# A change to a kernel

A Trainium2 kernel in raw Bass. Each change is traced through the code before it is run; then its result is given, and at the end why.

## The inputs

From the reference program:

~~~python
kernel_name = 'mk_macaron_d2_jaxref_r4_a1a2ec'
~~~

The reference program's inputs, by name, type and shape:

~~~text
L0_attn_x: float32 [8, 512, 256]
L0_attn_Wv: float32 [256, 256]
L0_attn_Wk: float32 [256, 256]
L0_attn_bk: float32 [256]
L0_attn_Wq: float32 [256, 256]
L0_attn_bq: float32 [256]
L0_attn_Wo: float32 [256, 256]
L0_ffn_w_gate: float32 [704, 256]
L0_ffn_w_up: float32 [704, 256]
L0_ffn_w_down: float32 [256, 704]
L1_attn_wq: float32 [256, 256]
L1_attn_aq: float32 [16, 256]
L1_attn_bq: float32 [256, 16]
L1_attn_wk: float32 [256, 256]
L1_attn_ak: float32 [16, 256]
L1_attn_bk: float32 [256, 16]
L1_attn_wv: float32 [256, 256]
L1_attn_av: float32 [16, 256]
L1_attn_bv: float32 [256, 16]
L1_attn_wo: float32 [256, 256]
L1_attn_ao: float32 [16, 256]
L1_attn_bo: float32 [256, 16]
L1_ffn_gamma_x: float32 [256]
L1_ffn_gamma_slot: float32 [256]
L1_ffn_slot_embeds: float32 [8, 128, 256]
L1_ffn_w1: float32 [256, 1024]
L1_ffn_w2: float32 [1024, 256]
~~~

## The kernel

This version passes the check below. Parts that the changes do not touch are left out, as marked.

~~~python
from contextlib import ExitStack
import numpy as np
import concourse.bass as bass
from concourse import mybir
B, T, D, P = 8, 512, 256, 128
NT = T // P
F, FC = 704, 6
FH = F // 2
NS, HID = 1024, 1024
NH, HD = 16, 16
# ... lines 11 to 17 stand in the diff
SLS, VA = 16.0, 16.0
# ... lines 19 to 53 left out
def at_a1(b):
    return AT["a1", b]
A1_GROUPS = [(t, j0, GROUP[t]) for t in range(NT) for j0 in range(0, 4, GROUP[t])]
NG = len(A1_GROUPS)
# ... lines 58 to 68 stand in the diff
A0_GROUPS = (((0,), P), ((1,), P), ((3, 2), 0))
def a0_columns(kb):
    return {0: (0, 0, 0), 1: (1, 0, 4 * P), 3: (2, 0, 7 * P), 2: (2, P, 8 * P)}[kb] + ((NT - kb) * P,)
# ... lines 72 to 78 stand in the diff
W_N = {k: i + 1 for i, k in enumerate(W_GROUPS)}
W_L = {k: i + 1 for i, k in enumerate(k for k in W_GROUPS if k[0] != "lora")}
# ... lines 81 to 109 left out
    def wait_ge(self, name, value):
        if value <= 0:
            return
        if self.notes is not None:
            self.notes.append(("wait", name, value))
        elif self.seen.get(name, 0) < value:
            self.eng.wait_ge(self.sems[name], value)
            self.seen[name] = value
    def tick(self):
        self.own += 1
        return self.own
# ... lines 121 to 123 left out
    def take(self, key, choice):
        if self.q.notes is not None:
            self.q.notes.append(("take", key, choice))
        else:
            for i in self.spots[key]:
                if i in self.free:
                    self.q.wait_ge(*self.free[i])
    def after(self, key, name, value):
        if self.q.notes is not None:
            self.q.notes.append(("after", key, name, value))
        else:
            for i in self.spots[key]:
                self.free[i] = (name, value)
# ... lines 137 to 142 left out
    def then_inc(self, sem, by=1):
        self.notes[-1][3:5] = [self.names[id(sem)], by]
# ... lines 145 to 153 left out
    def matmul(self, out, l, r, start, stop):
        n = self.each(out, 4 if l.dtype == mybir.dt.float32 else 1)
        tiles = 2 if l.shape[0] <= P // 2 else 1
        return self.note(max(25, n / 2.4 + 2.5) / tiles, None, n * l.shape[0] / P)
    def transpose(self, out, src, ident):
        return self.note(109 * src.shape[0] / P, None, 2 * src.shape[0])
    def activation(self, out, src, func, scale=1.0, bias=0.0, accum_out=None):
        plain = func in (mybir.ActivationFunctionType.Copy, mybir.ActivationFunctionType.Identity, mybir.ActivationFunctionType.Abs,
                         mybir.ActivationFunctionType.Square)
        rows = sum(not isinstance(z, (int, float)) for z in (scale, bias))
        return self.note((155 if accum_out is None else 345) + 100 * rows + self.each(out, 0.87), None if plain else func)
    def far(self, *aps):
        return any(z.name == "psum" for z in aps)
    def tensor_copy(self, out, src):
        return self.vec(out, 0.53 if not self.far(out, src) else 1.04, not self.far(out, src))
    def tensor_tensor(self, out, l, r, op):
        return self.note(900, port=True) if op == mybir.AluOpType.pow else self.vec(out, port=not self.far(out, l, r))
    def tensor_scalar(self, out, src, *args):
        return self.note(150 + self.each(out, 3.75)) if self.kind == "pool" else self.vec(out, 0.55, not self.far(out, src))
    def scalar_tensor_tensor(self, out, l, c, r, *args):
        return self.vec(out, port=not self.far(out, l, r))
# ... lines 175 to 182 left out
    def memset(self, out, *args):
        return self.vec(out)
    def dma_start_transpose(self, out, src):
        return self.note(1290, None, 2.0 * out.shape[0] * self.each(out))
    def dma_start(self, out, src, **kw):
        return self.note(635, None, out.shape[0] * self.each(out) * (2 if out.dtype == mybir.dt.float16 else 4))
# ... lines 189 to 193 left out
        self.due, self.lead, self.needs, self.take, self.table = due, [], [], None, None
# ... lines 195 to 238 left out
    for _ in range(ROUNDS):
# ... lines 240 to 246 left out
    for _ in range(TRIES):
# ... lines 248 to 257 left out
    for i, (key, _, needs) in enumerate(done):
# ... lines 259 to 264 left out
    for i, (key, _, _) in enumerate(done):
# ... lines 266 to 347 left out
        _, _, i, n, piece = entry
# ... lines 349 to 409 left out
    for part in parts:
# ... lines 411 to 413 left out
def chain(stage, n):
    for i in range(n):
        yield from stage(i)
# ... lines 417 to 420 left out
def build(nc, a):
    f32, bf16, f16 = mybir.dt.float32, mybir.dt.bfloat16, mybir.dt.float16
    ALU, ACT, AX = mybir.AluOpType, mybir.ActivationFunctionType, mybir.AxisListType.X
    ctx = ExitStack()
    with ctx:
        def sb(name, shape, dt, st=ctx):
            return st.enter_context(nc.sbuf_tensor(name, shape, dt))
        s = {}
        for name in (
# ... lines 430 to 435 left out
                "a0_xn", "a0_xT", "a0_xh", "a0_xl", "a0_pj", "a0_sg", "a0_qh", "a0_ql", "a0_kh", "a0_kl",
# ... lines 437 to 444 stand in the diff
                "f1_si", "f1_ss", "f1_sl2", "f1_sx", "f1_ex", "f1_uh", "f1_ul", "f1_t0", "f1_t1", "f1_z", "f1_w1",
# ... lines 446 to 456 left out
        w1 = [sb(f"f1w1{n}", [P, 2, HID], f16) for n in "hl"]
# ... lines 458 to 464 left out
        s2 = sb("f1s2", [P, 2, 3, NT], f32)
# ... lines 466 to 468 left out
        mr1 = sb("f1mr", [P, P], bf16)
# ... lines 470 to 478 stand in the diff
        wd = [sb(f"wd{n}", [P, FC, D], f16, stA) for n in "hl"]
        f0 = {"xh": sb("f0xh", [P, 2, D], f32, stA), "Yx": sb("f0Yx", [P, 2 * D], f32, stA), "Mx": sb("f0Mx", [P, 2 * D], f32, stA),
# ... lines 481 to 487 stand in the diff
        bias0 = sb("a0b", [P, 2, 2], f32, stB)
# ... lines 489 to 504 left out
        eT = sb("f1eT", [P, 2, 2, 4, T], f16, stD)
        u = sb("f1u", [P, 2, 512], f32, stD)
        xn = sb("f1xn", [P, NT, D], f32, stD)
# ... lines 508 to 514 stand in the diff
        pr1 = sb("f1pr", [P, 2, 8, D], f16, stD)
        ctx.callback(stA.close)
        ctx.callback(stD.close)
# ... lines 518 to 526 left out
        psum = ctx.enter_context(nc.psum_tensor("psum", [P, 8, 512], f32))
# ... lines 528 to 532 left out
        def spot(key):
# ... lines 534 to 539 stand in the diff
            if key[0] in ("gate", "up"):
# ... lines 541 to 547 left out
            if key[0] == "down":
                m, part = divmod(key[1], 2)
# ... lines 550 to 562 left out
        def sync(e, q, banks):
# ... lines 564 to 610 left out
            def a1_moves(b):
                S = at_a1(b)
# ... lines 613 to 635 stand in the diff
                q.wait_ge("f1_nh", j + 1)
# ... lines 637 to 642 left out
            def f1_slots(j):
                S = at_f1(j)
                for jp in range(4):
# ... lines 646 to 653 stand in the diff
                for n in range(8):
                    t, hf = divmod(n, 2)
# ... lines 656 to 658 left out
                    e.dma_start_transpose(eT[:, hf, :, :, qrows(t)].rearrange("p m i s -> p (m i) s"),
                                          ub[:, hf, :, :].rearrange("p m n -> p (m n)")).then_inc(s[f"f1_t{hf}"], 16)
# ... lines 661 to 669 left out
            def f0_hidden(f):
                S = at_f0(f)
                for t in range(NT):
                    ft = 4 * f + t
                    yield S + 10.0 + 10.0 * t + 14.6
                    q.wait_ge("w_k", 4)
                    q.wait_ge("f0_hl", ft + 1)
                    q.wait_ge("f0_dn", ft - 1)
                    e.dma_start_transpose(f0["hT"][:, t % 2, :, :].rearrange("p m (c n) -> p (m c) n", c=FC),
                                          hhl[:, t % 2, :, :].rearrange("p m n -> p (m n)")).then_inc(s[f"f0_h{t % 2}"], 16)
# ... lines 680 to 686 stand in the diff
                banks.take(key, choice)
                return psum[:, spot(key), :]
# ... lines 689 to 692 left out
            def tr(out, src):
                n = src.shape[0]
                return e.transpose(out, src, ident[:n, :n])
            def weights():
# ... lines 697 to 792 left out
            def f0_down(f):
                S = at_f0(f)
                for t in range(NT):
                    ft = 4 * f + t
                    G = S + 10.0 + 10.0 * t
                    hT = f0["hT"][:, t % 2, :, :]
                    for c in range(FC):
                        if c % 2 == 0:
                            yield G + 18.2 + 0.3 * c
# ... lines 802 to 808 stand in the diff
                    banks.after(("dn", ft), "f0_xu", ft + 1)
            def a0_front(b):
# ... lines 811 to 861 left out
            def a0_out(b):
                S = at_a0(b)
                vv, am = a0["v"], a0["a"]
                for tp in range(2):
                    for i in range(2):
                        t = 2 * tp + i
                        for kb in range(t + 1):
                            if kb in (0, 2):
                                yield S + 24.0 + 2.4 * t + 0.4 * kb
                            g, _, o, _ = a0_columns(kb)
                            q.wait_ge("a0_vl", 2 * b + kb // 2 + 1)
# ... lines 873 to 879 left out
            def a1_front(b):
                S = at_a1(b)
                xT = a1["xT"]
# ... lines 883 to 889 stand in the diff
                            ins = tr(v[:, o:o + P], a1["xh"][:, i, k * P:(k + 1) * P])
                    ins.then_inc(s["a1_xT"])
                    banks.after(("a1x", 2 * b + tp), "a1_xl", 2 * b + tp + 1)
                for i in range(4):
                    yield S + 9.0 + 1.6 * i
                    q.wait_ge("w_l", W_L["a1w", 3])
# ... lines 896 to 902 stand in the diff
                    ins.then_inc(s["a1_pj"])
                    banks.after(("a1p", 4 * b + i), "a1_sl", 4 * b + i + 1)
# ... lines 905 to 911 stand in the diff
                    banks.after(("a1v", 4 * b + t), "a1_vl", 4 * b + t + 1)
            def head_rows(odd, n):
                return slice(64 * odd, 64 * odd + n)
            def masks(turned, out):
                for half in range(2):
                    for odd in range(2):
                        rows, o = head_rows(odd, 64), (2 * turned + half) * P
                        ins = e.matmul(out[odd][:, 64 * half:64 * half + 64], neg[rows, o:o + P], neg[rows, 4 * P:4 * P + 64],
                                       start=False, stop=half == 1)
                return ins
            def a1_first(b):
                S = at_a1(b)
                for c in range(2):
                    for g, (t, j0, n) in enumerate(A1_GROUPS):
# ... lines 926 to 929 left out
                        W = (t + 1) * P
                        key = ("s1", (2 * b + c) * NG + g)
                        banks.take(key, PAIRS[:1])
                        for i in range(n):
                            j = 4 * c + j0 + i
                            sc = [psum[:, spot(key) + odd, i * W:(i + 1) * W] for odd in range(2)]
                            for odd in range(2):
                                rows = head_rows(odd, 48)
# ... lines 938 to 970 stand in the diff
                for c in range(2):
# ... lines 972 to 981 stand in the diff
                            for odd in range(2):
# ... lines 983 to 989 stand in the diff
                            banks.after(("cv", 8 * b + 4 * c + t), "a1_c", 8 * b + 4 * c + t + 1)
            def a1_out(b):
                S = at_a1(b)
                cT = a1["cT"]
                for c in range(2):
                    for t in range(NT):
                        n = 8 * b + 4 * c + t
# ... lines 997 to 1009 stand in the diff
                            banks.after(("ao", 4 * b + t), "a1_xu", 4 * b + t + 1)
            def f1_front(j):
                S = at_f1(j)
                for n in range(8):
                    t, hf = divmod(n, 2)
                    yield S + 12.5 + 2.0 * n
                    q.wait_ge("w_l", W_L["se", 3])
                    q.wait_ge("f1_ds", 4 * j)
                    q.wait_ge("f1_ex", 8 * j)
                    ns = slice(hf * 512, (hf + 1) * 512)
                    v = bank(("lg", 8 * j + n), ((4,), (5,), (6,), (7,), (2,), (3,)) if j < 13 else ANY)
                    q.wait_ge("f1_x", 80 * (j + 1))
                    for k in range(2):
                        ins = three(v, f1xT[:, 0, t, k, :], f1xT[:, 1, t, k, :], se[0][:, k, ns], se[1][:, k, ns], k == 0, k == 1)
                    ins.then_inc(s["f1_lg"])
                    banks.after(("lg", 8 * j + n), "f1_L", 8 * j + n + 1)
                for hf in range(2):
                    yield S + 30.0 + 1.0 * hf
                    q.wait_ge("f1_cm", j + 1)
                    v = bank(("dT", 2 * j + hf), ((4,), (5,), (6,), (7,), (2,), (3,)) if j < 13 else ANY)
                    for i in range(4):
                        c = (4 * hf + i) * P
                        ins = tr(v[:, i * P:(i + 1) * P], dd[:, c:c + P])
                    ins.then_inc(s["f1_dT"])
                    banks.after(("dT", 2 * j + hf), "f1_mn", 2 * j + hf + 1)
                yield S + 34.5
                q.wait_ge("f1_mt", j + 1)
                v = bank(("fm", j), ((4,), (5,), (6,), (7,), (2,), (3,)) if j < 13 else ANY)
                tr(v[0:16, 0:P], mt1[:, :, :].rearrange("p a n -> p (a n)")).then_inc(s["f1_mT"])
                banks.after(("fm", j), "f1_mr", j + 1)
            def f1_slots(j):
                S = at_f1(j)
                for jp in range(4):
                    yield S + 36.0 + 8.0 * jp
                    q.wait_ge("w_k", 2)
                    q.wait_ge("f1_mr", j + 1)
                    n = 4 * j + jp
                    v = bank(("bc", n), ((4,), (5,), (6,), (7,), (2,), (3,)) if j < 13 else ANY)
                    for i in range(2):
                        for part in range(2):
                            c = 8 * part + 2 * jp + i
                            ins = e.matmul(v[:, i * P:(i + 1) * P], idb[:, c:c + 1].broadcast_to([P, P]), mr1[:, :], start=part == 0, stop=part == 1)
                    ins.then_inc(s["f1_bc"])
                    banks.after(("bc", n), "f1_ds", n + 1)
            def f1_slots2(j):
                S = at_f1(j)
                for jp in range(4):
                    E = S + 36.0 + 8.0 * jp
                    n = 4 * j + jp
                    for i in range(2):
                        yield E + 5.6 + 2.5 * i
                        q.wait_ge("f1_nl", j + 1)
                        q.wait_ge("f1_el", n + 1)
                        es = slice(i * P, (i + 1) * P)
                        v = bank(("sl", 2 * n + i), ((4,), (5,), (6,), (7,), (2,), (3,)) if j < 13 else ANY)
                        for t in range(NT):
                            e.matmul(v[:, 0:D + 1], e1[:, jp % 2, 0, t, es], xn_h[:, t, 0:D + 1], start=t == 0, stop=False)
                            e.matmul(v[:, 0:D], e1[:, jp % 2, 0, t, es], xn_l[:, t, :], start=False, stop=False)
                            ins = e.matmul(v[:, 0:D + 1], e1[:, jp % 2, 1, t, es], xn_h[:, t, 0:D + 1], start=False, stop=t == NT - 1)
                        ins.then_inc(s["f1_sl"])
                        banks.after(("sl", 2 * n + i), "f1_sl2", 2 * n + i + 1)
            def f1_mlp(j):
                S = at_f1(j)
                for c in range(4):
                    C = S + 50.0 + 20.0 * c
                    for hp in range(4):
                        n = 16 * j + 4 * c + hp
                        for i in range(2):
                            yield C + 1.6 * hp + 0.8 * i
                            if i == 0:
                                q.wait_ge("w_sl", W_SPLIT["w2"])
                                q.wait_ge("f1_sx", 16 * (4 * j + c + 1))
                                q.wait_ge("f1_cb", 2 * j)
                                v = bank(("w1", n), ((4,), (5,), (6,), (7,), (2,), (3,)) if j < 13 else ANY)
# ... lines 1084 to 1090 stand in the diff
                S = at_f1(j)
                for c in range(4):
                    C = S + 50.0 + 20.0 * c
                    for m in range(2):
                        ms_ = slice(m * P, (m + 1) * P)
                        for k in range(8):
                            if k % 2 == 0:
                                yield C + 11.0 + 2.8 * m + 0.35 * k
                            if m == 0 and k == 0:
                                q.wait_ge("f1_cb", 2 * j)
                                q.wait_ge("f1_w1", 16 * j + 4 * c + 4)
# ... lines 1102 to 1106 left out
            def f1_combine(j):
                S = at_f1(j)
                for tp in range(2):
# ... lines 1110 to 1121 left out
                    ins.then_inc(s["f1_cb"])
# ... lines 1123 to 1129 stand in the diff
                st, mv, ve, rstd = ln[c]
                return e.activation(out, xb[:, b, t, :], ACT.Identity, bias=rstd[:, 1, t:t + 1], scale=rstd[:, 0, t:t + 1])
            def moments(c, b, name, away):
                st, _, ve, _ = ln[c]
# ... lines 1134 to 1137 left out
                e.activation(ve[:, 1, :], st[:, 0, 0:NT], ACT.Copy, scale=-1.0 / D).then_inc(s["act"])
                q.wait_ge("act", q.tick())
                for t in range(NT):
                    e.activation(away[:, t, :], xb[:, b, t, :], ACT.Square, bias=ve[:, 1, t:t + 1], accum_out=st[:, 1, t:t + 1]).then_inc(s[name + "_sq"])
            def f0_moments(f):
# ... lines 1143 to 1153 left out
            def weights():
                for i, (key, n) in enumerate(W_FOUR):
                    yield (5.0, 12.0, 19.0, 28.0)[i]
                    rows = slice(0, 64 if key == "tail" else P)
                    q.wait_ge("w_qy", i + 1)
                    e.activation(wq[key][1][rows, :], wq[key][0][rows, :], ACT.Abs, scale=MAGIC).then_inc(s["w_qr"])
# ... lines 1160 to 1273 left out
            def a1_front(b):
                S = at_a1(b)
                for tp in range(2):
# ... lines 1277 to 1284 left out
                    e.activation(a1["xT"][:, 0, :, 2 * tp * P:(2 * tp + 2) * P], psum[:, spot(("a1x", 2 * b + tp)), :].rearrange("p (k n) -> p k n", k=2),
                                 ACT.Copy).then_inc(s["a1_xh"])
                for i in range(4):
# ... lines 1288 to 1293 left out
                        q.wait_ge(f"a1_{'qk'[k]}0", 96 * (b + 1))
# ... lines 1295 to 1312 stand in the diff
                    for g, (t, j0, n) in enumerate(A1_GROUPS):
# ... lines 1314 to 1322 stand in the diff
                    for t in range(NT):
                        n = 8 * b + 4 * c + t
                        A = S + a1_done_at(c, t)
                        cv = psum[:, spot(("cv", n)), 0:8 * VN].rearrange("p (h n) -> p h n", h=8)
                        yield A + 1.2
                        q.wait_ge("a1_ri", n + 1)
                        q.wait_ge("a1_cT", n - 1)
                        e.activation(a1["c"][:, t % 2, :].rearrange("p (h d) -> p h d", d=HD), cv[:, :, HD + 1:VN], ACT.Copy).then_inc(s["a1_c0"])
                        yield A + 3.6
                        q.wait_ge("a1_cT", n + 1)
                        q.wait_ge("a1_o", 4 * (b - 1) + t + 1)
                        e.activation(a1["cT"][:, 0, c, qrows(t)], psum[:, spot(("cT", n)), 0:P], ACT.Copy).then_inc(s["a1_ch"])
# ... lines 1335 to 1391 left out
            def f1_mlp(j):
                S = at_f1(j)
                for c in range(4):
                    C = S + 50.0 + 20.0 * c
                    for hp in range(4):
# ... lines 1397 to 1399 left out
                        q.wait_ge("f1_w1", n + 1)
# ... lines 1401 to 1406 left out
                        e.activation(hT1[:, c % 2, 0, 2 * hp:2 * hp + 2, :], g2, ACT.Copy).then_inc(s["f1_hh"])
                    yield C + 17.5
                    q.wait_ge("f1_w2", 4 * j + c + 1)
                    q.wait_ge("f1_cb", 2 * j)
# ... lines 1411 to 1417 stand in the diff
                yield 0.0
                e.memset(mr1[:, :], 0.0).then_inc(s["w_k"])
                yield 8.5
                q.wait_ge("w_dmac", 16)
                e.tensor_copy(idb[:, :], cst[:, C_ID:C_ID + P]).then_inc(s["w_k"])
                for i in range(2):
                    e.memset(hhl[:, i, :, F:FC * P], 0.0).then_inc(s["w_k"])
            def weight_scales():
                for i, (key, w) in enumerate(W_FOUR):
# ... lines 1427 to 1429 left out
                    y, _, sc, rc = (z[0:n, :] for z in wq[key])
# ... lines 1431 to 1604 left out
                    e.scalar_tensor_tensor(x, psum[:, spot(("dn", ft)), 0:D], 0.5 / (HS * WS), x, ALU.mult, ALU.add).then_inc(s["f0_xu"])
# ... lines 1606 to 1632 left out
            def a0_scores(b):
                S = at_a0(b)
                for g, (kbs, m) in enumerate(A0_GROUPS):
# ... lines 1636 to 1646 left out
                    e.tensor_tensor(a0["a"][:, 1, o:o + w], af, a0["a"][:, 0, o:o + w], ALU.subtract).then_inc(s["a0_al"])
# ... lines 1648 to 1654 left out
                        e.scalar_tensor_tensor(x, psum[:, spot(("a0o", 2 * b + tp)), i * D:(i + 1) * D], cst[:, C_OUT:C_OUT + 1], x, ALU.mult, ALU.add).then_inc(s["a0_xu"])
# ... lines 1656 to 1666 stand in the diff
                q.wait_ge("f1_xu", 4 * (b + 1))
                q.wait_ge("f0_xn", 8 * B)
                q.wait_ge("a1_xn", 4 * b)
                normalize("x", b, "ln_ve")
                for tp in range(2):
# ... lines 1672 to 1674 left out
                    e.tensor_tensor(a1["xT"][:, 1, :, ts], psum[:, spot(("a1x", 2 * b + tp)), :].rearrange("p (k n) -> p k n", k=2), a1["xT"][:, 0, :, ts],
                                    ALU.subtract).then_inc(s["a1_xl"])
                for i in range(4):
# ... lines 1678 to 1680 left out
                    e.scalar_tensor_tensor(a1["st"][:, i % 2, 1, :], psum[:, spot(("a1p", 4 * b + i)), :], (0.25, 1.0)[k] / WS,
                                           a1["st"][:, i % 2, 0, :], ALU.mult, ALU.subtract).then_inc(s["a1_sl"])
                for t in range(NT):
                    yield S + 18.0 + 1.2 * t
                    q.wait_ge("a1_vh", 4 * b + t + 1)
                    e.scalar_tensor_tensor(a1["V"][:, b % 2, t, :, HD + 1:VN], psum[:, spot(("a1v", 4 * b + t)), 0:D].rearrange("p (h d) -> p h d", d=HD),
                                           VA / WS, a1["V"][:, b % 2, t, :, 0:HD], ALU.mult, ALU.subtract).then_inc(s["a1_vl"])
            def a1_max(b):
                S = at_a1(b)
                for c in range(2):
                    nm = a1["nm"][:, c, :, :]
# ... lines 1692 to 1713 stand in the diff
                    for g, (t, j0, n) in enumerate(A1_GROUPS):
                        i = (2 * b + c) * NG + g
# ... lines 1716 to 1723 stand in the diff
                for c in range(2):
                    for t in range(NT):
                        n = 8 * b + 4 * c + t
                        A = S + a1_done_at(c, t)
                        cv = psum[:, spot(("cv", n)), 0:8 * VN].rearrange("p (h n) -> p h n", h=8)
# ... lines 1729 to 1731 left out
                        q.wait_ge("a1_av", (2 * b + c) * NG + a1_last_group(t) + 1)
                        e.reciprocal(ri, cv[:, :, HD]).then_inc(s["a1_ri"])
                        yield A + 1.7
                        q.wait_ge("a1_c0", n + 1)
                        e.tensor_tensor(cs, cv[:, :, 0:HD], c3, ALU.add).then_inc(s["a1_ca"])
                        q.wait_ge("a1_ca", n + 1)
                        e.tensor_tensor(c3, cs, bc(ri, HD), ALU.mult).then_inc(s["a1_c"])
                        yield A + 4.2
                        q.wait_ge("a1_ch", n + 1)
                        e.tensor_tensor(cT[:, 1, c, qrows(t)], psum[:, spot(("cT", n)), 0:P], cT[:, 0, c, qrows(t)], ALU.subtract).then_inc(s["a1_cl"])
# ... lines 1742 to 1745 left out
                            e.scalar_tensor_tensor(x, psum[:, spot(("ao", 4 * b + t)), 0:D], 1.0 / (VA * WS), x, ALU.mult, ALU.add).then_inc(s["a1_xu"])
# ... lines 1747 to 1800 left out
                    e.tensor_reduce(mn[:, 4 * hf:4 * hf + 4], psum[:, spot(("dT", 2 * j + hf)), :].rearrange("p (i s) -> p i s", i=4), AX, ALU.max).then_inc(s["f1_mn"])
# ... lines 1802 to 1823 left out
                    e.tensor_tensor(d3, Lg[:, :, jp * 256:(jp + 1) * 256], psum[:, spot(("bc", n)), 0:2 * P].unsqueeze(1).broadcast_to([P, NT, 2 * P]),
                                    ALU.subtract).then_inc(s["f1_ds"])
# ... lines 1826 to 1841 left out
                        e.scalar_tensor_tensor(sb16[:, 1, :, i, :], psum[:, spot(("sl", 2 * n + i)), 0:D].rearrange("p (k n) -> p k n", k=2), si[:, i:i + 1],
                                               sb16[:, 0, :, i, :], ALU.mult, ALU.subtract).then_inc(s["f1_sl2"])
# ... lines 1844 to 1875 left out
        def gpsimd(e, q, banks):
# ... lines 1877 to 1897 left out
            def weights():
                yield 0.0
                e.memset(pw[:, 0:4], -0.5).then_inc(s["w_pw"])
                e.memset(pw[:, 4:8], 0.5).then_inc(s["w_pw"])
                yield 44.5
                q.wait_ge("w_sq", 1)
                e.tensor_tensor(wst[:, 120:128], mn[:, :], wst[:, 112:120], ALU.pow).then_inc(s["w_pw"])
# ... lines 1905 to 1915 left out
            def f0_hidden(f):
                S = at_f0(f)
                for t in range(NT):
                    ft = 4 * f + t
                    G = S + 10.0 + 10.0 * t
                    yield G + 11.2
                    q.wait_ge("f0_hy", ft + 1)
# ... lines 1923 to 1925 left out
                    q.wait_ge("f0_hh", ft + 1)
                    hh = hhl[:, t % 2, :, 0:F]
                    e.tensor_tensor(hh[:, 1, :], f0["h"][:, ft % 3, :], hh[:, 0, :], ALU.subtract).then_inc(s["f0_hl"])
            def a1_probs(b):
                S = at_a1(b)
                for c in range(2):
                    for g, (t, j0, n) in enumerate(A1_GROUPS):
                        i = (2 * b + c) * NG + g
# ... lines 1934 to 1941 stand in the diff
            def f1_second(j):
                S = at_f1(j)
                for n in range(8):
                    hf = n % 2
                    yield S + f1_e2_at(n) + 1.6
                    q.wait_ge("f1_uh", 8 * j + n + 1)
                    e.tensor_tensor(ub[:, hf, 1, :], u[:, hf, :], ub[:, hf, 0, :], ALU.subtract).then_inc(s["f1_ul"])
# ... lines 1949 to 1991 left out
~~~

## The check

Each version is built for the chip and then run in the instruction-level simulator with its race detector on. The run must end, and the outputs must be finite and agree with the reference within bounds. A version can fail by a data race, a semaphore race, a deadlock, NaN or inf, wrong values, a read of memory that it has not written, or a refusal by the build. The simulator fills memory that was never written with NaN and refuses most reads of bytes that still belong to an earlier tile.

## Change 1, to the kernel above

~~~diff
--- before.py
+++ after.py
@@ -11,7 +11,6 @@
 VN = 2 * HD + 1
 GROUP = (4, 2, 1, 1)
 DECAY = 0.99
-MAXROW = 4096.0
 WS, XS, HS = 64.0, 64.0, 16.0
 QS, AS, VS = 1024.0, 16.0, 1024.0
 WVO = 512.0
@@ -58,11 +57,11 @@
 def f1_e2_at(n):
     return 36.0 + 8.0 * (n // 2) + (0.5, 4.0)[n % 2]
 def a1_s1_at(c, g):
-    return 22.0 + c * 20.0 + 1.8 * g
+    return a1_s2_at(c, g) - 3.0
 def a1_s2_at(c, g):
-    return 64.0 + c * 36.0 + 2.4 * g + 2.2 * A1_GROUPS[g][0]
+    return 26.0 + c * 36.0 + 2.4 * g + 2.2 * A1_GROUPS[g][0]
 def a1_av_at(c, g):
-    return a1_s2_at(c, g) + 5.0
+    return a1_s2_at(c, g) + 8.0
 PAIRS = ((0, 1), (2, 3), (4, 5), (6, 7))
 ANY = tuple((i,) for i in (7, 6, 5, 4, 3, 2, 1, 0))
 LONG = ANY[:6]
@@ -72,7 +71,7 @@
 def a1_last_group(t):
     return max(g for g in range(NG) if A1_GROUPS[g][0] == t)
 def a1_done_at(c, t):
-    return a1_s2_at(c, a1_last_group(t)) + 6.0
+    return a1_s2_at(c, a1_last_group(t)) + 9.0
 W_GROUPS = ([("gate", i) for i in range(3)] + [("up", i) for i in range(3)] + [("tail", i) for i in range(2)] +
             [("down", i) for i in range(4)] + [("se", i) for i in range(4)] +
             [x for n in range(4) for x in (("lora", n), ("a1w", n))])
@@ -437,8 +436,8 @@
                 "a0_v", "a0_a", "a0_vh", "a0_vl", "a0_af", "a0_ah",
                 "a0_al", "a0_o", "a0_xu",
                 "a1_xn", "a1_xT", "a1_xh", "a1_xl", "a1_pj", "a1_sh", "a1_sl", "a1_q0", "a1_q1", "a1_k0", "a1_k1",
-                "a1_on", "a1_v", "a1_vh", "a1_vl", "a1_s1", "a1_m", "a1_mt", "a1_mT", "a1_mr", "a1_m0", "a1_m1",
-                "a1_s2", "a1_ex", "a1_ph", "a1_pl", "a1_av", "a1_ri", "a1_c0", "a1_ca", "a1_c", "a1_cT", "a1_ch",
+                "a1_on", "a1_v", "a1_vh", "a1_vl", "a1_s1", "a1_m",
+                "a1_ex", "a1_pT", "a1_ph", "a1_pl", "a1_av", "a1_ri", "a1_c0", "a1_ca", "a1_c", "a1_cT", "a1_ch",
                 "a1_cl", "a1_o", "a1_xu",
                 "f1_ve", "f1_rs", "f1_u", "f1_x", "f1_nh", "f1_nl", "f1_lg", "f1_L", "f1_ms",
                 "f1_cm", "f1_dT", "f1_mn", "f1_mt", "f1_mT", "f1_mr", "f1_bc", "f1_ds", "f1_dx", "f1_eh", "f1_el", "f1_sl",
@@ -470,9 +469,8 @@
         stA, stB, stC, stD = ExitStack(), ExitStack(), ExitStack(), ExitStack()
         a1 = {"xh": sb("a1xh", [P, 2, D], f32, stC), "xT": sb("a1xT", [P, 2, 2, T], f16, stC), "st": sb("a1st", [P, 2, 2, T], f16, stC),
               "Q": sb("a1Q", [P, 8, T], f16, stC), "K": sb("a1K", [P, 8, T], f16, stC), "V": sb("a1V", [P, 2, NT, NH, VN], f16, stC),
-              "PT": sb("a1PT", [P, 2, 2, T], f32, stC), "pr": sb("a1pr", [P, 2, 2, 2, T], f16, stC),
+              "pb": sb("a1pb", [P, 2, 6 * T], f16, stC), "pT": sb("a1pT", [P, 2, 16, P], f16, stC),
               "nm": sb("a1nm", [P, 2, 8, NT], f32, stC),
-              "mh": sb("a1mh", [P, 8, NT], f16, stC), "mt": sb("a1mt", [P, 2, 2, 4 * NT], f32, stC), "mr": sb("a1mr", [64, 2, P], f16, stC),
               "ri": sb("a1ri", [P, 2, 8], f32, stC), "c": sb("a1c", [P, 2, P], f32, stC), "cT": sb("a1cT", [P, 2, 2, T], f16, stC)}
         stC.close()
         wgu = [sb(f"wgu{n}", [P, 2, 2 * F], f16, stA) for n in "hl"]
@@ -481,7 +479,7 @@
               "scx": sb("f0scx", [P, 2, 2 * D // 16], f32, stA), "xT": sb("f0xT", [P, 2, 2, 2, 2, P], f16, stA),
               "h": sb("f0h", [P, 3, F], f32, stA), "Y": sb("f0Y", [P, 2, FC * P], f32, stA), "M": sb("f0M", [P, 2, FC * P], f32, stA),
               "sc": sb("f0sc", [P, 2, 2, F // 16], f32, stA), "hT": sb("f0hT", [P, 2, 2, FC * P], f16, stA),
-              "gap": sb("f0gap", [P, 704], f32, stA)}
+              "gap": sb("f0gap", [P, 704 + 672], f32, stA)}
         xhl = f0["Mx"][:, :].bitcast(f16).rearrange("p (m i d) -> p m i d", m=2, i=2)
         hhl = f0["M"][:, :, :].rearrange("p i n -> p (i n)").bitcast(f16).rearrange("p (i m n) -> p i m n", i=2, m=2)
         w0 = {n: [sb(f"a0w{n}{m}", [P, 2, D], f16, stB) for m in "hl"] for n in ("q", "k", "vo")}
@@ -508,7 +506,7 @@
         ub = xn[:, :, :].rearrange("p t d -> p (t d)").bitcast(f16).rearrange("p (i m n) -> p i m n", i=2, m=2)
         dd = sb("f1d", [P, NS], f32, stD)
         Lg = sb("f1L", [P, NT, NS], f32, stD)
-        sl = sb("f1sl", [P, 4, 2, 2, 2 * P], f16, stD)
+        sl = sb("f1sl", [P, 3, 2, 2, 2 * P], f16, stD)
         sb16 = sb("f1ss", [P, 2, 2, 2, P], f16, stD)
         gg = sb("f1g", [P, 2, 2, 2 * P], f32, stD)
         hT1 = sb("f1hT", [P, 2, 2, 8, 2 * P], f16, stD)
@@ -534,6 +532,9 @@
             return spots[key][0] if key in spots else 0
         def pair(key):
             return slice(spot(key), spot(key) + 2)
+        def probs(i, w):
+            v = a1["pb"][:, i % 2, :]
+            return v[:, 0:2 * w], v[:, 2 * w:4 * w], v[:, 2 * w:6 * w].bitcast(f32), v[:, 0:4 * w]
         def qrows(t):
             return slice(t * P, (t + 1) * P)
         def halves(key, src):
@@ -613,23 +614,24 @@
                 for i in range(4):
                     c, k = divmod(i, 2)
                     yield S + 12.5 + 1.6 * i
-                    q.wait_ge("a1_on", 5)
                     q.wait_ge("a1_sl", 4 * b + i + 1)
-                    q.wait_ge("a1_s2", (2 * (b - 1) + c + 1) * NG)
+                    q.wait_ge("a1_s1", (2 * (b - 1) + c + 1) * NG)
                     dst, kinds = ((a1["Q"], (0, 1, 0)), (a1["K"], (0, 0, 1)))[k]
                     for odd in range(2):
                         for part, kind in enumerate(kinds):
                             o = 64 * odd + 16 * part
                             e.dma_start(dst[o:o + 16, 4 * c:4 * c + 4, :],
                                         a1["st"][64 * odd:64 * odd + 64, i % 2, kind, :]).then_inc(s[f"a1_{'qk'[k]}{c}"], 16)
+            def a1_probs(b):
+                S = at_a1(b)
                 for c in range(2):
-                    yield S + 45.6 + 20.0 * c
-                    q.wait_ge("a1_mr", 2 * b + c + 1)
-                    for odd in range(2):
-                        for part in range(2):
-                            r_, o = 16 * (2 * odd + part), 64 * odd + 48 + part
-                            e.dma_start(a1["Q"][o:o + 1, 4 * c:4 * c + 4, :],
-                                        a1["mr"][r_:r_ + 16, c, :]).then_inc(s[f"a1_m{c}"], 16)
+                    for g, (t, j0, n) in enumerate(A1_GROUPS):
+                        i = (2 * b + c) * NG + g
+                        yield S + a1_s2_at(c, g) + 5.0
+                        w = n * (t + 1) * P
+                        q.wait_ge("a1_pl", i + 1)
+                        q.wait_ge("a1_av", i - 1)
+                        e.dma_start_transpose(a1["pT"][:, i % 2, 0:4 * w // P, :], probs(i, w)[3]).then_inc(s["a1_pT"], 16)
             def f1_rows(j):
                 S = at_f1(j)
                 yield S + 8.0
@@ -646,8 +648,8 @@
                     n = 4 * j + jp
                     yield S + 36.0 + 8.0 * jp + 11.5
                     q.wait_ge("f1_sl2", 2 * n + 2)
-                    q.wait_ge("f1_w1", 16 * (j - 1) + 4 * jp + 4)
-                    e.dma_start_transpose(sl[:, jp, :, :, :].rearrange("p m k (i n) -> p (m k i) n", i=2),
+                    q.wait_ge("f1_w1", 4 * (n - 2))
+                    e.dma_start_transpose(sl[:, n % 3, :, :, :].rearrange("p m k (i n) -> p (m k i) n", i=2),
                                           sb16[:, :, :, :, :].rearrange("p m k i n -> p (m k i n)")).then_inc(s["f1_sx"], 16)
             def f1_second(j):
                 S = at_f1(j)
@@ -680,7 +682,7 @@
             def last():
                 yield 1.0e6
                 q.wait_ge("out", 16 * B)
-            return [weights(), *[chain(z, B) for z in (load, a1_moves, store)],
+            return [weights(), *[chain(z, B) for z in (load, a1_moves, a1_probs, store)],
                     *[chain(z, 2 * B) for z in (f0_tokens, f0_hidden, f1_rows, f1_slots, f1_second)], last()]
         def tensor(e, q, banks):
             def bank(key, choice):
@@ -802,7 +804,7 @@
                         if c == 0:
                             q.wait_ge("w_k", 8)
                             q.wait_ge(f"f0_h{t % 2}", 16 * (ft // 2 + 1))
-                            v = bank(("dn", ft), ((2,), (3,), (4,), (5,), (6,), (7,)))[:, 0:D]
+                            v = bank(("dn", ft), ((2,),))[:, 0:D]
                         cs = slice(c * P, (c + 1) * P)
                         ins = three(v, hT[:, 0, cs], hT[:, 1, cs], wd[0][:, c, :], wd[1][:, c, :], c == 0, c == FC - 1)
                     ins.then_inc(s["f0_dn"])
@@ -883,7 +885,7 @@
                 for tp in range(2):
                     yield S + 3.4 + 3.0 * tp
                     q.wait_ge("a1_xn", 4 * b + 2 * tp + 2)
-                    v = bank(("a1x", 2 * b + tp), ((2,), (3,)))
+                    v = bank(("a1x", 2 * b + tp), ((2,), (3,), (4,), (5,), (6,), (7,)))
                     for k in range(2):
                         for i in range(2):
                             o = (2 * k + i) * P
@@ -896,7 +898,7 @@
                     q.wait_ge("a1_xl", 2 * b + 2)
                     c, k_ = divmod(i, 2)
                     q.wait_ge(f"a1_{'qk'[k_]}{1 - c}", 96 * (b + c))
-                    v = bank(("a1p", 4 * b + i), ((2,), (3,)))
+                    v = bank(("a1p", 4 * b + i), ((2,), (3,), (4,), (5,), (6,), (7,)))
                     W, cs = w1a["qk"[k_]], slice(c * P, (c + 1) * P)
                     for k in range(2):
                         ins = three(v, W[0][:, k, cs], W[1][:, k, cs], xT[:, 0, k, :], xT[:, 1, k, :], k == 0, k == 1)
@@ -905,7 +907,7 @@
                 for t in range(NT):
                     yield S + 16.0 + 1.2 * t
                     q.wait_ge("a1_av", 2 * NG * (b - 1))
-                    v = bank(("a1v", 4 * b + t), ((2,), (3,)))[:, 0:D]
+                    v = bank(("a1v", 4 * b + t), ((2,), (3,), (4,), (5,), (6,), (7,)))[:, 0:D]
                     for k in range(2):
                         ins = three(v, xT[:, 0, k, qrows(t)], xT[:, 1, k, qrows(t)], w1a["v"][0][:, k, :], w1a["v"][1][:, k, :], k == 0, k == 1)
                     ins.then_inc(s["a1_v"])
@@ -938,33 +940,6 @@
                                 e.matmul(sc[odd], a1["Q"][rows, j, qrows(t)], a1["K"][rows, j, 0:W], start=True, stop=False)
                             ins = masks(0, [z[:, t * P:W] for z in sc])
                         ins.then_inc(s["a1_s1"])
-                        banks.after(key, "a1_m", (2 * b + c) * NG + g + 1)
-            def a1_maxima(b):
-                S = at_a1(b)
-                for c in range(2):
-                    yield S + 44.2 + 20.0 * c
-                    q.wait_ge("a1_mt", 2 * b + c + 1)
-                    v = bank(("mT", 2 * b + c), ((2,), (3,)))
-                    tr(v[0:64, 0:P], a1["mt"][:, :, :, :].rearrange("p o q n -> p (o q n)")).then_inc(s["a1_mT"])
-                    banks.after(("mT", 2 * b + c), "a1_mr", 2 * b + c + 1)
-            def a1_second(b):
-                S = at_a1(b)
-                for c in range(2):
-                    for g, (t, j0, n) in enumerate(A1_GROUPS):
-                        yield S + a1_s2_at(c, g)
-                        q.wait_ge(f"a1_m{c}", 64 * (b + 1))
-                        W = (t + 1) * P
-                        key = ("s2", (2 * b + c) * NG + g)
-                        banks.take(key, PAIRS[:1])
-                        for i in range(n):
-                            j = 4 * c + j0 + i
-                            for kb in range(t + 1):
-                                sc = [psum[:, spot(key) + odd, i * W + kb * P:i * W + (kb + 1) * P] for odd in range(2)]
-                                for odd in range(2):
-                                    rows = head_rows(odd, 50)
-                                    ins = e.matmul(sc[odd], a1["K"][rows, j, qrows(kb)], a1["Q"][rows, j, qrows(t)], start=True, stop=kb < t)
-                            ins = masks(1, sc)
-                        ins.then_inc(s["a1_s2"])
                         banks.after(key, "a1_ex", (2 * b + c) * NG + g + 1)
             def a1_values(b):
                 S = at_a1(b)
@@ -972,10 +947,10 @@
                     for g, (t, j0, n) in enumerate(A1_GROUPS):
                         yield S + a1_av_at(c, g)
                         q.wait_ge("a1_vl", 4 * b + 4)
-                        q.wait_ge("a1_on", 5)
-                        q.wait_ge("a1_pl", (2 * b + c) * NG + g + 1)
+                        q.wait_ge("a1_on", 1)
+                        q.wait_ge("a1_pT", 16 * ((2 * b + c) * NG + g + 1))
                         if j0 == 0:
-                            cv = bank(("cv", 8 * b + 4 * c + t), ((3,), (2,)))[:, 0:8 * VN].rearrange("p (h n) -> p h n", h=8)
+                            cv = bank(("cv", 8 * b + 4 * c + t), ((3,), (2,), (4,), (5,), (6,), (7,)))[:, 0:8 * VN].rearrange("p (h n) -> p h n", h=8)
                         W = (t + 1) * P
                         slot = ((2 * b + c) * NG + g) % 2
                         for i in range(n):
@@ -983,7 +958,7 @@
                                 h = 2 * (j0 + i) + odd
                                 for kb in range(t + 1):
                                     for m in range(2):
-                                        ins = e.matmul(cv[:, h, :], a1["pr"][:, slot, m, odd, i * W + kb * P:i * W + (kb + 1) * P],
+                                        ins = e.matmul(cv[:, h, :], a1["pT"][:, slot, (2 * m + odd) * n * (t + 1) + i * (t + 1) + kb, :],
                                                        a1["V"][:, b % 2, kb, 8 * c + h, :], start=kb == 0 and m == 0, stop=kb == t and m == 1)
                         ins.then_inc(s["a1_av"])
                         if g == a1_last_group(t):
@@ -997,13 +972,13 @@
                         A = S + a1_done_at(c, t)
                         yield A + 3.0
                         q.wait_ge("a1_c", n + 1)
-                        v = bank(("cT", n), ((2,), (3,)))[:, 0:P]
+                        v = bank(("cT", n), ((2,), (3,), (4,), (5,), (6,), (7,)))[:, 0:P]
                         tr(v, a1["c"][:, t % 2, :]).then_inc(s["a1_cT"])
                         banks.after(("cT", n), "a1_cl", n + 1)
                         if c == 1:
                             yield A + 5.0
                             q.wait_ge("a1_cl", n + 1)
-                            v = bank(("ao", 4 * b + t), ((2,), (3,)))[:, 0:D]
+                            v = bank(("ao", 4 * b + t), ((2,), (3,), (4,), (5,), (6,), (7,)))[:, 0:D]
                             for k in range(2):
                                 ins = three(v, cT[:, 0, k, qrows(t)], cT[:, 1, k, qrows(t)], w1a["o"][0][:, k, :], w1a["o"][1][:, k, :], k == 0, k == 1)
                             ins.then_inc(s["a1_o"])
@@ -1084,7 +1059,7 @@
                             hs = slice((2 * hp + i) * P, (2 * hp + i + 1) * P)
                             for k in range(2):
                                 ins = three(v[:, i * 256:(i + 1) * 256], w1[0][:, k, hs], w1[1][:, k, hs],
-                                            sl[:, c, 0, k, :], sl[:, c, 1, k, :], k == 0, k == 1)
+                                            sl[:, (4 * j + c) % 3, 0, k, :], sl[:, (4 * j + c) % 3, 1, k, :], k == 0, k == 1)
                         ins.then_inc(s["f1_w1"])
                         banks.after(("w1", n), "f1_g", n + 1)
             def f1_mlp2(j):
@@ -1123,7 +1098,7 @@
                     banks.after(("cb", 2 * j + tp), "f1_xu", 4 * j + 2 * tp + 2)
             return [weights(), retention_weights(),
                   *[chain(z, 2 * B) for z in (f0_gate, f0_down)],
-                  *[chain(z, B) for z in (a0_front, a0_values, a0_scores, a0_out, a1_front, a1_first, a1_maxima, a1_second, a1_values, a1_out)],
+                  *[chain(z, B) for z in (a0_front, a0_values, a0_scores, a0_out, a1_front, a1_first, a1_values, a1_out)],
                   *[chain(z, 2 * B) for z in (f1_front, f1_slots, f1_slots2, f1_mlp, f1_mlp2, f1_combine)]]
         def scalar(e, q, banks):
             def scaled(c, b, out, t):
@@ -1295,18 +1270,11 @@
                     e.activation(a1["st"][:, i % 2, 0, :], psum[:, spot(("a1p", 4 * b + i)), :], ACT.Copy, scale=(0.25, 1.0)[k] / WS).then_inc(s["a1_sh"])
                 for t in range(NT):
                     yield S + 17.2 + 1.2 * t
-                    q.wait_ge("a1_on", 5)
+                    q.wait_ge("a1_on", 1)
                     q.wait_ge("a1_v", 4 * b + t + 1)
                     q.wait_ge("a1_av", 2 * NG * (b - 1))
                     e.activation(a1["V"][:, b % 2, t, :, 0:HD], psum[:, spot(("a1v", 4 * b + t)), 0:D].rearrange("p (h d) -> p h d", d=HD), ACT.Copy,
                                  scale=VA / WS).then_inc(s["a1_vh"])
-            def a1_maxima(b):
-                S = at_a1(b)
-                for c in range(2):
-                    yield S + 44.9 + 20.0 * c
-                    q.wait_ge("a1_mT", 2 * b + c + 1)
-                    q.wait_ge(f"a1_m{c}", 64 * b)
-                    e.activation(a1["mr"][:, c, :], psum[0:64, spot(("mT", 2 * b + c)), 0:P], ACT.Copy).then_inc(s["a1_mr"])
             def a1_probs(b):
                 S = at_a1(b)
                 for c in range(2):
@@ -1314,9 +1282,14 @@
                         i = (2 * b + c) * NG + g
                         yield S + a1_s2_at(c, g) + 1.0
                         w = n * (t + 1) * P
-                        q.wait_ge("a1_s2", i + 1)
-                        q.wait_ge("a1_pl", i - 1)
-                        e.activation(a1["PT"][:, i % 2, :, 0:w], psum[:, pair(("s2", i)), 0:w], ACT.Exp).then_inc(s["a1_ex"])
+                        q.wait_ge("a1_m", i + 1)
+                        q.wait_ge("a1_pT", 16 * (i - 1))
+                        x, W = probs(i, w)[2], (t + 1) * P
+                        for odd in range(2):
+                            for k in range(n):
+                                ins = e.activation(x[:, odd * w + k * W:odd * w + (k + 1) * W], psum[:, spot(("s1", i)) + odd, k * W:(k + 1) * W], ACT.Exp,
+                                                   bias=a1["nm"][:, c, 4 * odd + j0 + k, t:t + 1])
+                        ins.then_inc(s["a1_ex"])
             def a1_ctx(b):
                 S = at_a1(b)
                 for c in range(2):
@@ -1411,7 +1384,7 @@
                     e.activation(pr1[:, 0, 2 * c:2 * c + 2, :], psum[:, spot(("w2", 4 * j + c)), :].rearrange("p (m d) -> p m d", m=2), ACT.Copy).then_inc(s["f1_ph"])
             return [weights(), weight_halves(), retention_weights(), straight(),
                   *[chain(z, 2 * B) for z in (f0_tokens, f0_hidden, f0_halves)],
-                  *[chain(z, B) for z in (f0_moments, a0_moments, a0_front, a0_qk, a0_values, a0_scores, a1_front, a1_maxima, a1_probs, a1_ctx)],
+                  *[chain(z, B) for z in (f0_moments, a0_moments, a0_front, a0_qk, a0_values, a0_scores, a1_front, a1_probs, a1_ctx)],
                   *[chain(z, 2 * B) for z in (f1_front, f1_rows, f1_weights, f1_slots, f1_second, f1_mlp)]]
         def vector(e, q, banks):
             def weights():
@@ -1656,11 +1629,7 @@
             def a1_constants():
                 yield at_a1(0) - 5.0
                 q.wait_ge("f0_xu", 2 * B * NT)
-                e.memset(a1["K"][32:64, :, :], MAXROW).then_inc(s["a1_on"])
-                e.memset(a1["K"][96:128, :, :], MAXROW).then_inc(s["a1_on"])
                 e.memset(a1["V"][:, :, :, :, HD:HD + 1].rearrange("p i t h n -> p (i t h) n"), 1.0).then_inc(s["a1_on"])
-                e.memset(a1["Q"][32:64, :, :], 0.0).then_inc(s["a1_on"])
-                e.memset(a1["Q"][96:128, :, :], 0.0).then_inc(s["a1_on"])
             def a1_front(b):
                 S = at_a1(b)
                 yield S
@@ -1692,22 +1661,11 @@
                     for g, (t, j0, n) in enumerate(A1_GROUPS):
                         yield S + a1_s1_at(c, g) + 1.0
                         q.wait_ge("a1_s1", (2 * b + c) * NG + g + 1)
+                        q.wait_ge("a1_ex", (2 * (b - 1) + c) * NG + g + 1)
                         w = (t + 1) * P
                         out = nm[:, :, t].rearrange("p (o j) -> p o j", o=2)[:, :, j0:j0 + n]
                         src = psum[:, pair(("s1", (2 * b + c) * NG + g)), 0:n * w].rearrange("p o (i k) -> p o i k", i=n)
                         e.tensor_reduce(out, src, AX, ALU.max, negate=True).then_inc(s["a1_m"])
-                    yield S + 43.0 + 20.0 * c
-                    q.wait_ge("a1_m", (2 * b + c + 1) * NG)
-                    mh, mt = a1["mh"], a1["mt"]
-                    e.tensor_scalar(mh[:, :, :], nm, 1.0 / MAXROW, None, ALU.mult).then_inc(s["dve"])
-                    q.wait_ge("dve", q.tick())
-                    q.wait_ge("a1_mT", 2 * b + c)
-                    m2 = mh[:, :, :].rearrange("p (o j) t -> p o (j t)", o=2)
-                    e.tensor_copy(mt[:, :, 0, :], m2).then_inc(s["dve"])
-                    k = q.tick()
-                    q.wait_ge("dve", k)
-                    e.scalar_tensor_tensor(mt[:, :, 1, :], nm.rearrange("p (o j) t -> p o (j t)", o=2), 1.0 / MAXROW, m2,
-                                           ALU.mult, ALU.subtract).then_inc(s["a1_mt"])
             def a1_probs(b):
                 S = at_a1(b)
                 for c in range(2):
@@ -1716,8 +1674,8 @@
                         yield S + a1_s2_at(c, g) + 1.9
                         w = n * (t + 1) * P
                         q.wait_ge("a1_ex", i + 1)
-                        q.wait_ge("a1_av", i - 1)
-                        e.tensor_copy(a1["pr"][:, i % 2, 0, :, 0:w], a1["PT"][:, i % 2, :, 0:w]).then_inc(s["a1_ph"])
+                        hi, _, x, _ = probs(i, w)
+                        e.tensor_copy(hi, x).then_inc(s["a1_ph"])
             def a1_ctx(b):
                 S = at_a1(b)
                 cT = a1["cT"]
@@ -1934,8 +1892,8 @@
                         yield S + a1_s2_at(c, g) + 2.8
                         w = n * (t + 1) * P
                         q.wait_ge("a1_ph", i + 1)
-                        e.tensor_tensor(a1["pr"][:, i % 2, 1, :, 0:w], a1["PT"][:, i % 2, :, 0:w], a1["pr"][:, i % 2, 0, :, 0:w],
-                                        ALU.subtract).then_inc(s["a1_pl"])
+                        hi, lo, x, _ = probs(i, w)
+                        e.tensor_tensor(lo, x, hi, ALU.subtract).then_inc(s["a1_pl"])
             def f1_powers(j):
                 yield at_f1(j) + 2.0
                 powers("p", "f1_ve", "f1_rs", j + 1, True)
~~~

### Trace

1. The hunks, in order.
 - `MAXROW` goes. The `a1_s1_at`, `a1_s2_at`, `a1_av_at` and `a1_done_at` plan times move.
 - Semaphores `a1_mt`, `a1_mT`, `a1_mr`, `a1_m0`, `a1_m1` and `a1_s2` go; `a1_pT` comes.
 - `PT`, `pr`, `mh`, `mt`, `mr` go; `pb` [P,2,3072] f16 and `pT` [P,2,16,P] f16 come. `gap` grows by 672 floats, and `sl` drops from four slots to three.
 - `probs(i, w)` carves hi, lo and an fp32 x out of one `pb` slot.
 - Sync: the Q/K moves wait on `a1_s1`. The max-row DMAs go, and `a1_probs` issues a DMA transpose per group. `f1_slots` uses slot n % 3.
 - Tensor: `dn` is limited to bank 2 and the a1 keys get banks 2..7. `a1_maxima` and `a1_second` go, the s1 pair is freed by `a1_ex`, and `a1_values` reads `pT`. The sl index is modulo 3.
 - Scalar: Exp per head with bias `nm`, from the s1 banks.
 - Vector: four memsets go, the reduce waits on `a1_ex`, the mh/mt work goes, and the hi copy uses `pb`.
 - Pool: lo = x - hi in place.

2. Space. Old a1 in bytes: xh 2048, xT 4096, st 4096, Q 8192, K 8192, V 8448, PT 8192, pr 8192, nm 256, mh 64, mt 256, mr 512, ri 64, c 1024, cT 4096, which is 57728. New: 35072 + pb 12288 + pT 8192 + 256 + 64 + 1024 + 4096 = 60992. The stA list: 11264 + 6144 + 3×2048 + 256 + 4096 + 8448 + 6144 + 6144 + 704 + 6144 = 55488, plus gap 5504, is 60992. The a1 area ends exactly where stA ends, so it does not run into whatever follows. The net growth past stA is 2688, less 2048 from `sl` (8192 to 6144). The whole total cannot be formed.

3. Does `probs` stay inside its slot? w = n(t+1)128: t=0 gives 4·1·128 = 512, t=1 gives 512, t=2 gives 384, t=3 gives 512. 6w is at most 3072, the slot's width. x takes bytes 4w to 12w and lo takes bytes 4w to 8w. Pool writes element k at 4w+2k and reads it at 4w+4k, so an ascending pass never overwrites an unread x. Hi lies in bytes 0 to 4w, apart from x. GpSimd touches SBUF only.

4. Transposed indices. hi is ordered (odd, head k, key), so its 128-column block is odd·n(t+1) + k(t+1) + kb, and lo adds 2w/P = 2n(t+1). The reader uses `(2 * m + odd) * n * (t + 1) + i * (t + 1) + kb`, the same number; its largest at t=3 is 3·4+3 = 15 of 16. Each block becomes [key, query], which as stationary operand gives query rows against V. 2-byte data, 128 partitions and an SP issue meet the DMA transpose rules.

5. Exp operands. The reduce writes `nm[:, :, t]` at o·4 + j0 + k, negated. The bias reads `4 * odd + j0 + k, t`, the same cell. exp(score - max) is what the 50-row product formed before. Scores come from `head_rows(odd, 48)`, whose three 16-row parts are all DMA-written, so the dropped memsets of rows 32..63 leave no unwritten row read. `a1_on` now gets one increment, and every printed wait asks for 1.

6. Reuse of `nm` and the s1 pair. At b=1, c=0, g=0 the reduce waits for `a1_ex` ≥ 1, the earlier reader of that cell. ACT waits on `a1_m` i+1, so the reduce ends before Exp, and PE takes banks 0 and 1 after `a1_ex`. Several Exps share one increment on the last; ScalarE is strict FIFO. The Q/K moves wait on `a1_s1`, now the only reader of Q and K.

7. `sl`. At n=3 the wait is `f1_w1` ≥ 4, all of chunk 0's readers; at n=4 it is 8. The reader uses (4j+c) % 3, the same n. This closes.

8. Now the new DMA semaphore. Can two increments meet one `a1_pT` wait? The writer is `e.dma_start_transpose(... probs(i, w)[3]).then_inc(s["a1_pT"], 16)` on SP, after `q.wait_ge("a1_pl", i + 1)` and `q.wait_ge("a1_av", i - 1)`. Take the first trips:
 - i=0: DMA 0 is issued at `a1_pl` ≥ 1.
 - i=1: it needs `a1_pl` ≥ 2 and `a1_av` ≥ 0. Exp 1 waited for `a1_pT` ≥ 16·0, nothing. So DMA 1 can be issued while DMA 0 flies.
 - i=2: it needs `a1_av` ≥ 1, hence PE's pass over group 0, and Exp 2 needs `a1_pT` ≥ 16.

9. PE waits for group 0 with `q.wait_ge("a1_pT", 16 * (... + g + 1))` = 16. With DMAs 0 and 1 in flight, 16 can be made of some increments from DMA 0 and some from DMA 1. Does any other line order them? DMA 1's chain goes Exp 1, hi copy 1, lo 1, and none waits for DMA 0. Slot 1 of `pb` and `pT` differs from slot 0, so reuse adds nothing.

10. A middle trip, i=12. DMA 12 needs `a1_av` ≥ 11 (group 10 done) and Exp 12 needs `a1_pT` ≥ 176 (DMAs 0..10). DMA 11 can still be in flight while PE waits for 192 for it. The last pair, 174 and 175, is alike. Exp i's own wait, 16(i-1), has the same fault with DMAs i-2 and i-1.

11. Does sharing a queue order them? The Trainium skill's DMA page says completion is not FIFO per issuing engine, and that two DMAs in flight on one semaphore let a wait pass early, so it asks for one semaphore per in-flight slot. Compare others of the kernel's two-slot transposes: `s[f"f0_h{t % 2}"]` and `s[f"f1_t{hf}"]` have one semaphore per slot. `f1_sx` has one, with the single buffer `sb16` behind it. `a1_q0` and its kin are awaited only at the full 96. `a1_pT` alone has two slots and one name.

12. Could the left-out planner put a wait in SP's stream that orders the pair? Its lines are left out. The printed waits on other chains concern other semaphores, and nothing ties PE's group g pass to DMA g+1 before its issue. The plan spaces groups by about 2.4, near one transpose plus its fixed cost, but spacing is no ordering.

13. PSUM banks. `a1v`, `cv` and the rest use the take/after books as before, with wider choice; each key still names its last reader. No fault shows.

14. Weighing. Values, space, indices and slot reuse hold. The fault met first is the wait on `a1_pT` that increments of two unordered transposes can meet. It is present on the first two groups and on every later pair, whatever the timing. A stale read of `pT` would be its consequence. The forecast is a semaphore race; a pass would need the detector to treat SP's DMAs as finishing in order.

Verdict before the run: it fails with a semaphore race (chance of passing: 17 in 100).

### Result

The version failed with a semaphore race.

~~~text
SemaphoreRace: SP (I-528) increments semaphore 195:s_a1_pT from 16 to 32 and is not ordered after Activation (I-5411)'s wait for it >= 16, which can be met by SP (I-512) (incremented it to 16) and also by this update: on hardware the wait may pass after either.
~~~

## Trying a fix

Step 10's last sentence names it, with step 8's trips: Activation I-5411 is group 2's Exp waiting for `a1_pT` >= 16, SP I-512 is DMA 0 and I-528 is DMA 1 (16 to 32). Step 9's Tensor wait shares the fault. Each slot needs its own semaphore.

~~~diff
--- before.py
+++ after.py
@@ -438,5 +438,5 @@
                 "a1_xn", "a1_xT", "a1_xh", "a1_xl", "a1_pj", "a1_sh", "a1_sl", "a1_q0", "a1_q1", "a1_k0", "a1_k1",
                 "a1_on", "a1_v", "a1_vh", "a1_vl", "a1_s1", "a1_m",
-                "a1_ex", "a1_pT", "a1_ph", "a1_pl", "a1_av", "a1_ri", "a1_c0", "a1_ca", "a1_c", "a1_cT", "a1_ch",
+                "a1_ex", "a1_pT0", "a1_pT1", "a1_ph", "a1_pl", "a1_av", "a1_ri", "a1_c0", "a1_ca", "a1_c", "a1_cT", "a1_ch",
                 "a1_cl", "a1_o", "a1_xu",
                 "f1_ve", "f1_rs", "f1_u", "f1_x", "f1_nh", "f1_nl", "f1_lg", "f1_L", "f1_ms",
@@ -632,5 +632,5 @@
                         q.wait_ge("a1_pl", i + 1)
                         q.wait_ge("a1_av", i - 1)
-                        e.dma_start_transpose(a1["pT"][:, i % 2, 0:4 * w // P, :], probs(i, w)[3]).then_inc(s["a1_pT"], 16)
+                        e.dma_start_transpose(a1["pT"][:, i % 2, 0:4 * w // P, :], probs(i, w)[3]).then_inc(s[f"a1_pT{i % 2}"], 16)
             def f1_rows(j):
                 S = at_f1(j)
@@ -949,5 +949,6 @@
                         q.wait_ge("a1_vl", 4 * b + 4)
                         q.wait_ge("a1_on", 1)
-                        q.wait_ge("a1_pT", 16 * ((2 * b + c) * NG + g + 1))
+                        gi = (2 * b + c) * NG + g
+                        q.wait_ge(f"a1_pT{gi % 2}", 16 * (gi // 2 + 1))
                         if j0 == 0:
                             cv = bank(("cv", 8 * b + 4 * c + t), ((3,), (2,), (4,), (5,), (6,), (7,)))[:, 0:8 * VN].rearrange("p (h n) -> p h n", h=8)
@@ -1284,5 +1285,5 @@
                         w = n * (t + 1) * P
                         q.wait_ge("a1_m", i + 1)
-                        q.wait_ge("a1_pT", 16 * (i - 1))
+                        q.wait_ge(f"a1_pT{i % 2}", 16 * (i // 2))
                         x, W = probs(i, w)[2], (t + 1) * P
                         for odd in range(2):
~~~

DMA i is number i // 2 + 1 on its semaphore. DMA i + 2, the next one there, waits for `a1_av` >= i + 1, after Tensor's wait for DMA i. Exp i waits for DMA i - 2, and DMA i follows that Exp through `a1_ph` and `a1_pl`. One semaphore is added where six went. A second fault, in the widened banks or the overlaid space, may still be hidden. Chance of passing: 80 in 100.

The patched version passed the check.

The run confirms that per-slot semaphores remove the race, and the checker finds no second fault. That is a cure: each threshold now counts only transfers of its own slot, and adjacent transposes may still overlap. The patch gives up nothing of the change beyond adding one semaphore. The patched version was not run on a chip.

## Why change 1 failed

A wait for a count is safe from an increment that it did not count when that increment is ordered after the wait, or after the increments that it did count; here DMA 1's increment is ordered after neither. The Trainium skill's DMA page adds that completion is not FIFO per issuing engine.

A chip is exposed: an Exp could overwrite `pb` while a transpose still reads it, or PE could read a stale `pT`. Before the change, PE waited on compute's `a1_pl`.

The trace in hindsight. The forecast was right, and steps 8 to 11 decided it. Step 9 led with PE's wait, while the checker reported the one in step 10's last sentence; both were exposed. The byte sums (57728, 60992, 55488), the indices (block 15 of 16) and the thresholds recount correctly.

Step 12 rested on the left-out planner; the result settles that nothing there ordered the second transpose after Activation's wait. Its spacing of about 2.4 holds only between groups of one `t`: `a1_s2_at` puts groups 0 and 1, the reported pair, 4.6 apart, though spacing orders nothing either way. Step 13 rested on left-out lines too. The patched version keeps the wider banks, the in-place subtraction of step 3 and the three-slot `sl` of step 7, so its pass bears out steps 3, 4, 7 and 13 under the check, though no run tried any of them alone.

To carry over, when several DMAs increment one completion semaphore, check whether a later transfer can be issued before every wait that counts an earlier one but not it has passed; if so, and if nothing orders it after the earlier transfer's completion, add one of these orders, wait only for the total, or split the semaphore, for example one per slot with thresholds counted per slot. The same check then applies to each of the split semaphores.
